# A change to a kernel

A Trainium2 kernel in raw Bass. Each change is traced through the code before it is run; then its result is given, and at the end why.

## The inputs

The reference program's inputs, by name, type and shape:

~~~text
x: float32 [6250, 256]
src: int32 [100000]
dst: int32 [100000]
edge_attr_64: float32 [100000, 64]
L0_gnn_W1: float32 [256, 576]
L0_gnn_b1: float32 [256]
L0_gnn_W2: float32 [256, 256]
L0_gnn_b2: float32 [256]
L0_gnn_W_ih: float32 [768, 256]
L0_gnn_b_ih: float32 [768]
L0_gnn_W_hh: float32 [768, 256]
L0_gnn_b_hh: float32 [768]
L1_gnn_W_u: float32 [8, 256]
L1_gnn_b_u: float32 [8]
L1_gnn_W_v: float32 [8, 256]
~~~

## The kernel

This version passes the check below. Parts that the changes do not touch are left out, as marked.

~~~python
import concourse.bass as bass
from concourse import mybir
from contextlib import ExitStack
F32 = mybir.dt.float32
I32 = mybir.dt.int32
BF16 = mybir.dt.bfloat16
ALU = mybir.AluOpType
ACT = mybir.ActivationFunctionType
AX = mybir.AxisListType
P = 128
N, E, H, ED, NH = 6250, 100000, 256, 64, 8
NB = -(-N // P)
NP = NB * P
PAD = NP - 1
HALF = 8
GROUP = 2 * HALF
NG = -(-E // (P * GROUP))
NT = NG * GROUP
NTX = NT + 2 * GROUP
HC = H // P
CH = 7
CQ = NT // CH
UNR = 7
NI = NB // UNR
NTAB = 2
SROWS = NP + 5 * P
SPIECE = SROWS // P // (NI - 1) * (H + 1)
UW = H + 1
XW = H + NH
XT = 880
XG = XT // GROUP
XC = 8
XQ = XT // XC
BT = NB + 1
EPS = 1e-5
SLOPE = 0.2
LOW = -1e30
NSPLIT = 3
WIN = 2
PACK = 4
# ... lines 41 to 46 stand in the diff
assert NB == NG
assert XT >= NT + 2 * NB - 2 and XT % GROUP == 0 and XT == XC * XQ and XQ <= P and GROUP % (PAIR * PACK) == 0
assert NB % UNR == 0 and NT % CH == 0
def flat(ap):
    return ap.rearrange("p o n -> p (o n)")
def nth(i, j):
    return i * UNR + (j + 1)
def pipeline(engine, stages):
    def one_pass(i, first):
        for j in range(UNR):
            for behind, stage in stages:
                if j >= behind:
                    stage(i, j - behind)
                elif not first:
                    stage(i - 1, UNR + j - behind)
    one_pass(0, True)
    with engine.Fori(1, NI) as i:
        one_pass(i, False)
    for j in range(UNR, UNR + max(behind for behind, _ in stages)):
        for behind, stage in stages:
            if 0 <= j - behind < UNR:
                stage(NI - 1, j - behind)
class Mem:
    def __init__(self, nc, stack, prefix=""):
        self.nc, self.stack, self.prefix, self.sems = nc, stack, prefix, []
    def sb(self, name, shape, dt=F32):
        return self.stack.enter_context(self.nc.sbuf_tensor(self.prefix + name, shape, dt))
    def ps(self, name, shape, dt=F32):
        return self.stack.enter_context(self.nc.psum_tensor(self.prefix + name, shape, dt))
    def sem(self, name):
        self.sems.append(self.stack.enter_context(self.nc.semaphore(self.prefix + name)))
        return self.sems[-1]
    def clear_sems(self):
        with self.nc.Block() as block:
            @block.gpsimd
            def _(pool):
# ... lines 83 to 86 left out
    def link(self, instruction):
        self.n += 1
        instruction.then_inc(self.sem, 1)
        self.engine.wait_ge(self.sem, self.base + self.n)
# ... lines 91 to 94 left out
def running_sums(nc, chain, a, b, width):
    d = 1
    while d < width:
        chain.link(nc.vector.tensor_copy(b[:, 0:d], a[:, 0:d]))
        chain.link(nc.vector.tensor_tensor(b[:, d:width], a[:, d:width], a[:, 0:width - d], ALU.add))
        a, b, d = b, a, 2 * d
    return a
def split_float(nc, chain, source, rest, parts):
    chain.link(nc.vector.tensor_copy(parts[0], source))
    chain.link(nc.vector.tensor_tensor(rest, source, parts[0], ALU.subtract))
    chain.link(nc.vector.tensor_copy(parts[1], rest))
    chain.link(nc.vector.tensor_tensor(parts[2], rest, parts[1], ALU.subtract))
def unpack(nc, word):
    return [nc.s_assert_within((word // 64 ** n) % 64, 0, NB - 1,
                               skip_runtime_bounds_check_because="a rank is below the number of nodes") for n in range(PACK)]
# ... lines 110 to 115 left out
def setup_phase(nc, K, D, A):
# ... lines 117 to 121 left out
    with ExitStack() as st:
# ... lines 123 to 152 left out
        ones = m.sb("ones", [P, P])
# ... lines 154 to 158 left out
        before = m.sb("before", [CQ, CH])
# ... lines 160 to 179 left out
        sums = [m.sb(f"sums{i}", [P, NB]) for i in range(2)]
# ... lines 181 to 197 left out
        crossed = [m.sb(f"crossed{i}", [P, NB]) for i in range(2)]
# ... lines 199 to 208 left out
        odd = m.sb("odd", [P, NB])
# ... lines 210 to 226 left out
        w1_in, weights_in, bias_in = m.sem("w1_in"), m.sem("weights_in"), m.sem("bias_in")
        consts, masks, floats, rows_out = m.sem("consts"), m.sem("masks"), m.sem("floats"), m.sem("rows_out")
        dst_out = m.sem("dst_out")
        turned, kept, dve_step = m.sem("turned"), m.sem("kept"), m.sem("dve_step")
        x_in = [m.sem(f"x_in{j}") for j in range(UNR)]
        x_turned, xT_ready, ab_done = m.sem("x_turned"), m.sem("xT_ready"), m.sem("ab_done")
        a_ready, b_ready, parts_ready = m.sem("a_ready"), m.sem("b_ready"), m.sem("parts_ready")
# ... lines 234 to 243 left out
        first_jobs, jobs = [], []
        for o in range(HC):
# ... lines 246 to 249 left out
            jobs.append((w1c2[:, o, :], K["W1cT"][:, cols]))
        for o in range(3 * HC):
            for k in range(HC):
                jobs.append((whh[:, o, k * P:(k + 1) * P], K["WhhT"][:, k, o * P:(o + 1) * P]))
                jobs.append((wih[:, o, k * P:(k + 1) * P], wihT[:, k, o * P:(o + 1) * P]))
        jobs += [(wuv[:, k * P:(k + 1) * P], K["WuvT"][:, k, :]) for k in range(HC)]
        FJ, JOBS = len(first_jobs), len(first_jobs) + len(jobs)
# ... lines 257 to 265 left out
        def _(sp):
# ... lines 267 to 273 left out
                sp.dma_start(rawi[name][0:tail, CH - 1, :],
                             e[whole:whole + tail * P].rearrange("(q p) -> q p", p=P)).then_inc(sem, 16)
                sp.dma_start(rawi[name][tail:tail + 1, CH - 1, 0:rest],
                             e[whole + tail * P:E].rearrange("(q p) -> q p", q=1)).then_inc(sem, 16)
            sp.wait_ge(consts, 1)
            load_edges("dst", dst_in)
            sp.wait_ge(consts, 2)
            e = A["dst"]
            sp.dma_start(previ[0:1, 0, 1:P], e[0:P - 1].rearrange("(q p) -> q p", q=1)).then_inc(prev_in, 16)
            sp.dma_start(previ[1:CQ, 0, :], e[P - 1:CQ * P - 1].rearrange("(q p) -> q p", p=P)).then_inc(prev_in, 16)
            sp.dma_start(previ[:, 1:CH - 1, :],
                         e[CQ * P - 1:whole - 1].rearrange("(c q p) -> q c p", q=CQ, p=P)).then_inc(prev_in, 16)
            sp.dma_start(previ[0:tail, CH - 1, :],
                         e[whole - 1:whole + tail * P - 1].rearrange("(q p) -> q p", p=P)).then_inc(prev_in, 16)
            sp.dma_start(previ[tail:tail + 1, CH - 1, 0:rest + 1],
                         e[whole + tail * P - 1:E].rearrange("(q p) -> q p", q=1)).then_inc(prev_in, 16)
            sp.wait_ge(consts, 3)
            load_edges("src", src_in)
            sp.dma_start(w1[:, :, :], A["W1"].rearrange("(o p) k -> p o k", p=P)).then_inc(w1_in, 16)
            for b in range(UNR):
                sp.dma_start(xs[:, b, :], A["x"][b * P:(b + 1) * P, :]).then_inc(x_in[b], 16)
            def table_part(n, source):
                sp.dma_start(D["EX"][:, n * P:(n + 1) * P].rearrange("(c q) p -> q c p", q=CQ), source).then_inc(x_table_out, 16)
            sp.wait_ge(marked, 1)
            table_part(0, prev[:, :, :])
            table_part(1, rawf["src"][:, :, :])
            table_part(2, rawf["dst"][:, :, :])
            def load_x(b):
                count = min(P, N - b * P)
                sp.wait_ge(x_turned, b - UNR + 1)
                sp.dma_start(xs[0:count, b % UNR, :], A["x"][b * P:b * P + count, :]).then_inc(x_in[b % UNR], 16)
            def store_a(b):
                sp.wait_ge(a_ready, b + 1)
                sp.dma_start(D["A"][b * P:(b + 1) * P, :], a_rows[:, b % UNR, :]).then_inc(a_out[b % UNR], 16)
            for b in range(NB + 3):
                if b + UNR < NB:
# ... lines 310 to 323 stand in the diff
            sp.wait_ge(x_keys_ready, 1)
            sp.dma_start(D["lo_rows"].rearrange("(c q) p -> q c p", q=XQ), xlo[:, :, :]).then_inc(x_out, 16)
            sp.dma_start(D["flag_rows"].rearrange("(c q) p -> q c p", q=XQ), xrows[:, :, 0:P]).then_inc(x_out, 16)
            sp.wait_ge(x_keys_ready, 2)
            sp.dma_start(D["keys"].rearrange("k (c q) -> (k c) q", q=XQ), xkeysT[:, :]).then_inc(x_out, 16)
            sp.wait_ge(x_out, 48)
            for j in range(UNR):
                sp.wait_ge(a_out[j], 16 * NI)
        @blk.gpsimd
        def _(pool):
            for mat in (K["ident"], next_node, next_block):
                nc.gpsimd.memset(mat[:, :], 0.0).then_inc(masks, 1)
            for mat in (K["before"], upto, under):
                nc.gpsimd.memset(mat[:, :], 1.0).then_inc(masks, 1)
            nc.gpsimd.iota(node_i[:, :], pattern=[[P, NB]], base=0, channel_multiplier=1).then_inc(masks, 1)
            nc.gpsimd.iota(column_i[:, :], pattern=[[1, P]], base=0, channel_multiplier=0).then_inc(masks, 1)
            nc.gpsimd.iota(xnum_i[:, :], pattern=[[XQ, XC]], base=0, channel_multiplier=1).then_inc(masks, 1)
            pool.wait_ge(masks, 9)
            for mat, op, fill, base, step, sign in ((K["ident"], ALU.not_equal, 1.0, 0, -1, 1), (K["before"], ALU.is_gt, 0.0, 0, -1, 1),
                                                    (upto, ALU.is_ge, 0.0, 0, 1, -1), (under, ALU.is_gt, 0.0, 0, 1, -1),
                                                    (next_node, ALU.not_equal, 1.0, 1, -1, 1),
                                                    (next_block, ALU.not_equal, 1.0, 1 - P, -P, 1)):
                nc.gpsimd.affine_select(out=mat[:, :], in_=mat[:, :], compare_op=op, fill=fill, base=base,
                                        pattern=[[step, P]], channel_multiplier=sign).then_inc(masks, 1)
            pool.wait_ge(tiles_ready, 1)
            pool.wait_ge(dst_out, 32)
            pool.indirect_dma_start(first_rows[:, :], None, D["dst_rows"],
                                    bass.IndirectOffsetOnAxis(ap=first_tile_i[:, 0:1], axis=0)).then_inc(first_in, 16)
            for b in range(NB):
                if b % UNR == 0 and b >= KEPT * UNR:
                    pool.wait_ge(rows_done, b // UNR - KEPT + 1)
                pool.indirect_dma_start(rows[:, b % (KEPT * UNR), :], None, D["dst_rows"],
                                        bass.IndirectOffsetOnAxis(ap=tile_i[:, b:b + 1], axis=0)).then_inc(rows_in[b // UNR], 16)
            pool.wait_ge(x_mapped, 1)
            pool.wait_ge(x_table_out, 48)
            for c in range(XC):
# ... lines 360 to 373 left out
        def _(act):
# ... lines 375 to 381 left out
            act.dma_start(D["B"][NP:NP + P, :], zeros[:, 0:NSPLIT * H // 2].bitcast(BF16)).then_inc(rows_out, 16)
            act.dma_start(K["bgate"][:, 0:3 * H], A["b_ih"].partition_broadcast(P)).then_inc(bias_in, 16)
            act.dma_start(bhh[:, :], A["b_hh"][0:2 * H].partition_broadcast(P)).then_inc(bias_in, 16)
            act.dma_start(K["bgate"][:, 3 * H:4 * H], A["b_hh"][2 * H:3 * H].partition_broadcast(P)).then_inc(bias_in, 16)
            act.dma_start(K["bu"][:, :], A["b_u"].partition_broadcast(P)).then_inc(bias_in, 16)
            with nc.allow_non_contiguous_dma(reason="256 words over the partitions"):
                act.dma_start(b2col[:, :], A["b2"].rearrange("(o p) -> p o", p=P)).then_inc(bias_in, 16)
            def clear_sums(t, piece):
                v = D[f"S{t}"].rearrange("n w -> (n w)").rearrange("(p r w) -> p r w", p=P, w=SPIECE)
                act.dma_start(v[:, piece, :].rearrange("p (k w) -> p k w", w=ZW),
                              zeros[:, :].unsqueeze(1).to_broadcast([P, SPIECE // ZW, ZW])).then_inc(tables_clear, 16)
            def keep_job(n, target):
                act.wait_ge(turned, n + 1)
                rows_n, cols_n = target.shape
                nc.scalar.copy(target, psJ[n % 2][0:rows_n, 0:cols_n]).then_inc(kept, 1)
            def keep_xT(b):
                act.wait_ge(x_turned, b + 1)
                nc.scalar.copy(xT[:, b % FEW, :], psX[b % 2][:, 0:H]).then_inc(xT_ready, 1)
            def keep(b):
                act.wait_ge(b_ready, b + 1)
                if b >= UNR:
                    act.wait_ge(a_out[b % UNR], 16 * (b // UNR))
                nc.scalar.copy(a_rows[:, b % UNR, :], psA[b % 4][:, 0:H]).then_inc(a_ready, 1)
                if b >= RING:
                    act.wait_ge(b_out[b % RING], 16 * (b // RING))
                nc.scalar.copy(parts[:, b % RING, 0:H], b_rows[:, b % FEW, :]).then_inc(hi_ready, 1)
            def keep_mid(b):
                act.wait_ge(rest_ready, b + 1)
                nc.scalar.copy(parts[:, b % RING, H:2 * H], b_rest[:, b % FEW, :]).then_inc(mid_ready, 1)
            for n, (_, target) in enumerate(first_jobs):
                keep_job(n, target)
            pieces = NTAB * PIECES
            for b in range(NB + 4):
                if b < NB:
                    keep_xT(b)
                if 2 <= b < NB + 2:
# ... lines 418 to 423 stand in the diff
                if b == 5:
                    act.wait_ge(ask, 6)
                    act.dma_start(D["loc_rows"][0:NT, :].rearrange("(c q) p -> q c p", q=CQ), loc16[:, :, :]).then_inc(loc_out, 16)
                    act.dma_start(D["loc_rows"][NT:NTX, :], locpad[:, :]).then_inc(loc_out, 16)
                if b == 8:
                    act.wait_ge(ask, 7)
                    act.dma_start(D["blocks"].rearrange("(c n) o -> c (n o)", c=CH), word_i[:, :]).then_inc(words_out, 16)
# ... lines 431 to 438 stand in the diff
            act.wait_ge(rows_out, 48)
            act.wait_ge(loc_out, 32)
            act.wait_ge(words_in, 16)
        @blk.tensor
        def _(pe):
            def turn(source, target):
                nrows, ncols = source.shape
                return nc.tensor.transpose(target[0:ncols, 0:nrows], source, K["ident"][0:nrows, 0:nrows])
            def turn_job(n, source):
                if n >= 2:
                    pe.wait_ge(kept, n - 1)
                turn(source, psJ[n % 2]).then_inc(turned, 1)
            def turn_x(b):
                if b >= 2:
                    pe.wait_ge(xT_ready, b - 1)
                pe.wait_ge(x_in[b % UNR], 16 * (b // UNR + 1))
                for k in range(HC):
                    t = nc.tensor.transpose(psX[b % 2][:, k * P:(k + 1) * P], xs[:, b % UNR, k * P:(k + 1) * P], K["ident"][:, :])
                t.then_inc(x_turned, 1)
            def project(b):
                pe.wait_ge(xT_ready, b + 1)
                if b >= 4:
                    pe.wait_ge(a_ready, b - 3)
                for k in range(HC):
                    t = nc.tensor.matmul(psA[b % 4][:, :], xT[:, b % FEW, k * P:(k + 1) * P], W1abT[:, k, :],
                                         start=(k == 0), stop=(k == HC - 1))
                t.then_inc(ab_done, 1)
            pe.wait_ge(masks, 15)
            pe.wait_ge(ask, 1)
            for c in range(CH):
                nc.tensor.matmul(psR[:, 0:NB], hotp[:, c, :], hotb[:, c, :], start=(c == 0), stop=(c == CH - 1))
            for c in range(CH):
                t = nc.tensor.matmul(psK[0:BT, 0:1], less[:, c, :], ones[0:CQ, 0:1], start=(c == 0), stop=(c == CH - 1))
            t.then_inc(answer, 1)
            pe.wait_ge(ask, 2)
            nc.tensor.matmul(psR[:, 0:NB], upto[:, :], hist[:, :], start=True, stop=False)
            nc.tensor.matmul(psR[:, 0:NB], ones[:, :], sums[1][:, :], start=False, stop=True).then_inc(answer, 1)
            pe.wait_ge(ask, 3)
            for c in range(4):
                turn(fresh[:, c, :], psR[:, c * CQ:(c + 1) * CQ])
            for c in range(4, CH):
                t = turn(fresh[:, c, :], psK[:, (c - 4) * CQ:(c - 3) * CQ])
            t.then_inc(answer, 1)
            pe.wait_ge(w1_in, 16)
            for n, (source, _) in enumerate(first_jobs):
                turn_job(n, source)
            pe.wait_ge(kept, FJ)
            for b in range(NB + 1):
                if b < NB:
                    turn_x(b)
                if b >= 1:
                    project(b - 1)
                if b == 1:
                    pe.wait_ge(ask, 4)
                    for c in range(CH):
                        bank, at = (psR, c) if c < 4 else (psK, c - 4)
                        t = nc.tensor.matmul(bank[0:CQ, at * P:(at + 1) * P], freshT[:, c * CQ:(c + 1) * CQ], upto[:, :], start=True, stop=True)
                    t.then_inc(answer, 1)
                if b == 3:
                    pe.wait_ge(ask, 5)
                    nc.tensor.matmul(psR[0:CQ, 0:CH], under[0:CQ, 0:CQ], total[:, :], start=True, stop=False)
                    nc.tensor.matmul(psR[0:CQ, 0:CH], ones[0:CQ, 0:CQ], before[:, :], start=False, stop=True).then_inc(answer, 1)
                if b == 5:
                    pe.wait_ge(ask, 6)
                    turn(block[:, :], psK[:, 3 * CQ:4 * CQ]).then_inc(answer, 1)
                if b == 7:
                    pe.wait_ge(ask, 7)
                    for c in range(4):
                        turn(rawf["src"][:, c, :], psR[:, c * CQ:(c + 1) * CQ])
                    for c in range(4, CH):
                        t = turn(rawf["src"][:, c, :], psK[:, (c - 4) * CQ:(c - 3) * CQ])
                    t.then_inc(answer, 1)
                if b == 9:
# ... lines 512 to 517 stand in the diff
                    nc.tensor.matmul(psK[:, 1:NB], next_block[:, :], edges_to[:, 0:NB - 1], start=True, stop=True).then_inc(answer, 1)
                if b == SHIFT_AT + 1:
                    pe.wait_ge(ask, 10)
                    nc.tensor.matmul(psR[:, 0:NB], upto[:, :], any_in[:, :], start=True, stop=False)
                    nc.tensor.matmul(psR[:, 0:NB], ones[:, :], sums[1][:, :], start=False, stop=True)
                    nc.tensor.matmul(psK[:, 0:1], ones[:, :], sums[0][:, NB - 1:NB], start=True, stop=True).then_inc(answer, 1)
                if b == SHIFT_AT + 4:
                    pe.wait_ge(ask, 11)
                    for c in range(XC):
                        t = turn(xrows[:, c, P:2 * P], (psR if c < 4 else psK)[:, c % 4 * XQ:(c % 4 + 1) * XQ])
                    t.then_inc(answer, 1)
                if b == SHIFT_AT + 7:
                    pe.wait_ge(ask, 12)
                    for c in range(XC):
                        t = turn(xrows[:, c, 2 * P:3 * P], (psR if c < 4 else psK)[:, c % 4 * XQ:(c % 4 + 1) * XQ])
                    t.then_inc(answer, 1)
# ... lines 534 to 545 stand in the diff
                for k in range(HC):
                    t = nc.tensor.matmul(psJ[(JOBS + n) % 2][:, 0:HALF3], stationary[k], wihT[:, k, cols], start=(k == 0), stop=(k == HC - 1))
                t.then_inc(turned, 1)
        @blk.vector
        def _(dve):
            c = Chain(dve, dve_step)
            link = c.link
            def add_bias(b):
                if b >= FEW:
                    dve.wait_ge(rest_ready, b - FEW + 1)
                dve.wait_ge(ab_done, b + 1)
                nc.vector.tensor_tensor(b_rows[:, b % FEW, :], psA[b % 4][:, H:2 * H], bias1[:, :], ALU.add).then_inc(b_ready, 1)
            def leave_rest(b):
                if b >= FEW:
                    dve.wait_ge(parts_ready, b - FEW + 1)
                dve.wait_ge(hi_ready, b + 1)
                nc.vector.tensor_tensor(b_rest[:, b % FEW, :], b_rows[:, b % FEW, :], parts[:, b % RING, 0:H], ALU.subtract).then_inc(rest_ready, 1)
            def leave_low(b):
                dve.wait_ge(mid_ready, b + 1)
                nc.vector.tensor_tensor(parts[:, b % RING, 2 * H:3 * H], b_rest[:, b % FEW, :], parts[:, b % RING, H:2 * H],
                                        ALU.subtract).then_inc(parts_ready, 1)
            def passes(first, last):
                for b in range(first, last + 1):
                    if 1 <= b < NB + 1:
                        add_bias(b - 1)
                    if 3 <= b < NB + 3:
                        leave_rest(b - 3)
                    if b >= 5:
                        leave_low(b - 5)
            nc.vector.memset(rawi["dst"][:, :, :], PAD).then_inc(consts, 1)
            link(nc.vector.memset(previ[:, :, :], PAD))
            nc.vector.memset(previ[0:1, 0, 0:1], -1).then_inc(consts, 1)
            nc.vector.memset(rawi["src"][:, :, :], PAD).then_inc(consts, 1)
            nc.vector.memset(minus[:, :], -1.0)
            nc.vector.memset(padrow[:, :], float(PAD))
            nc.vector.memset(locpad[:, :], 0.0)
            nc.vector.memset(ones[:, :], 1.0)
            nc.vector.memset(K["eps"][:, :], EPS)
            nc.vector.memset(K["neghalf"][:, :], -0.5)
            nc.vector.memset(K["srcT"][:, NT:NTX], float(PAD))
            nc.vector.memset(K["blocks"][:, :], 0)
            nc.vector.memset(zeros[:, :], 0.0)
            dve.wait_ge(masks, 9)
            nc.vector.tensor_copy(xnum[:, :], xnum_i[:, :])
            nc.vector.tensor_copy(node[:, :], node_i[:, :])
            link(nc.vector.tensor_copy(column[:, :], column_i[:, :]))
            nc.vector.tensor_scalar(K["winid"][:, 0:1], node[:, 0:1], 0.0, None, ALU.add)
            nc.vector.tensor_scalar(K["winid"][:, 1:2], node[:, 0:1], float(P), None, ALU.add)
            nc.vector.tensor_scalar(K["spare"][:, :], node[:, 0:1], float(NP), None, ALU.add)
            nc.vector.tensor_scalar(limit[:, :], node[:, 0:1], float(P), None, ALU.mult)
            dve.wait_ge(dst_in, 48)
            nc.vector.tensor_copy(rawf["dst"][:, :, :], rawi["dst"][:, :, :]).then_inc(floats, 1)
            nc.vector.tensor_scalar(hi_i[:, :], rawi["dst"][:, :, 0], 7, None, ALU.arith_shift_right)
            link(nc.vector.tensor_scalar(lo_i[:, :], rawi["dst"][:, :, 0], P - 1, None, ALU.bitwise_and))
            nc.vector.tensor_copy(hi[:, :], hi_i[:, :])
            link(nc.vector.tensor_copy(lo[:, :], lo_i[:, :]))
            nc.vector.tensor_tensor(less[:, :, :], column[0:CQ, 0:BT].unsqueeze(1).to_broadcast([CQ, CH, BT]),
                                    hi[:, :].unsqueeze(2).to_broadcast([CQ, CH, BT]), ALU.is_gt)
            nc.vector.tensor_tensor(hotp[:, :, :], column[0:CQ, :].unsqueeze(1).to_broadcast([CQ, CH, P]),
                                    lo[:, :].unsqueeze(2).to_broadcast([CQ, CH, P]), ALU.is_equal)
            nc.vector.tensor_tensor(hotb[:, :, :], column[0:CQ, 0:NB].unsqueeze(1).to_broadcast([CQ, CH, NB]),
                                    hi[:, :].unsqueeze(2).to_broadcast([CQ, CH, NB]), ALU.is_equal).then_inc(ask, 1)
            dve.wait_ge(src_in, 48)
            nc.vector.tensor_copy(rawf["src"][:, :, :], rawi["src"][:, :, :]).then_inc(floats, 1)
            dve.wait_ge(prev_in, 80)
            link(nc.vector.tensor_copy(prev[:, :, :], previ[:, :, :]))
            dve.wait_ge(answer, 1)
# ... lines 613 to 621 stand in the diff
            link(nc.vector.tensor_tensor(fresh[:, :, :], rawf["dst"][:, :, :], prev[:, :, :], ALU.not_equal))
            dve.wait_ge(answer, 2)
            link(nc.vector.tensor_scalar(tile[:, :], psR[:, 0:NB], -1.0, 0.0, ALU.add, ALU.max))
            link(nc.vector.tensor_scalar(tile_i[:, :], tile[:, :], 1.0, None, ALU.add))
            dve.sem_inc(tiles_ready, 1)
            nc.vector.tensor_scalar(prev[:, :, :], fresh[:, :, :], LOW, None, ALU.mult).then_inc(marked, 1)
            dve.sem_inc(ask, 1)
            dve.wait_ge(answer, 3)
            nc.vector.tensor_copy(freshT[:, 0:4 * CQ], psR[:, 0:4 * CQ])
            nc.vector.tensor_copy(freshT[:, 4 * CQ:NT], psK[:, 0:3 * CQ]).then_inc(ask, 1)
            dve.wait_ge(bias_in, 96)
            nc.vector.tensor_copy(b2cols[:, :, :], b2col[:, :].unsqueeze(2).to_broadcast([P, HC, P])).then_inc(b2_ready, 1)
            nc.vector.tensor_tensor(K["bgate"][:, 0:2 * H], K["bgate"][:, 0:2 * H], bhh[:, :], ALU.add)
            passes(0, 1)
            dve.wait_ge(answer, 4)
            nc.vector.tensor_copy(count[:, 0:4, :], psR[0:CQ, :].rearrange("q (c p) -> q c p", p=P))
            link(nc.vector.tensor_copy(count[:, 4:CH, :], psK[0:CQ, 0:3 * P].rearrange("q (c p) -> q c p", p=P)))
            link(nc.vector.tensor_copy(total[:, :], count[:, :, P - 1]))
            link(nc.vector.tensor_copy(run[0][:, :], total[:, :]))
            run_to = running_sums(nc, c, run[0], run[1], CH)
            nc.vector.tensor_tensor(before[:, :], run_to[:, :], total[:, :], ALU.subtract).then_inc(ask, 1)
            passes(2, 3)
            dve.wait_ge(answer, 5)
            link(nc.vector.tensor_copy(total[:, :], psR[0:CQ, 0:CH]))
            link(nc.vector.tensor_tensor(rank0[:, :], total[:, :], fresh[:, :, 0], ALU.add))
            link(nc.vector.tensor_scalar(rank0_i[:, :], rank0[:, :], -1.0, None, ALU.add))
            link(nc.vector.tensor_scalar(hi_i[:, :], rank0_i[:, :], 7, None, ALU.arith_shift_right))
            link(nc.vector.tensor_scalar(block[:, :], hi_i[:, :], float(NB - 1), None, ALU.min))
            link(nc.vector.tensor_scalar(shift[:, :], block[:, :], -float(P), -1.0, ALU.mult, ALU.add))
            link(nc.vector.tensor_tensor(shift[:, :], shift[:, :], total[:, :], ALU.add))
            link(nc.vector.tensor_tensor(count[:, :, :], count[:, :, :], shift[:, :].unsqueeze(2).to_broadcast([CQ, CH, P]), ALU.add))
            nc.vector.tensor_copy(loc16[:, :, :], count[:, :, :]).then_inc(ask, 1)
            passes(4, 5)
            dve.wait_ge(answer, 6)
            link(nc.vector.tensor_copy(blockT[:, :, :], psK[0:CH, 3 * CQ:4 * CQ].rearrange("c (n k) -> c n k", k=PACK)))
            link(nc.vector.tensor_copy(word[:, :], blockT[:, :, PACK - 1]))
            for k in reversed(range(PACK - 1)):
                link(nc.vector.scalar_tensor_tensor(word[:, :], word[:, :], 64.0, blockT[:, :, k], ALU.mult, ALU.add))
            nc.vector.tensor_copy(word_i[:, :], word[:, :]).then_inc(ask, 1)
            passes(6, 7)
            dve.wait_ge(answer, 7)
            nc.vector.tensor_copy(K["srcT"][:, 0:4 * CQ], psR[:, 0:4 * CQ])
            link(nc.vector.tensor_copy(K["srcT"][:, 4 * CQ:NT], psK[:, 0:3 * CQ]))
            dve.wait_ge(first_in, 16)
            link(nc.vector.tensor_scalar(first_rows[:, :], first_rows[:, :], limit[0:BT, 0:1], None, ALU.is_lt))
            link(nc.vector.tensor_reduce(part_of[:, :], first_rows[:, :], AX.X, ALU.add))
            nc.vector.tensor_scalar(spread[:, 0, :], K["ident"][0:BT, 0:BT], first_tile[:, 0:1], None, ALU.mult)
            nc.vector.tensor_scalar(spread[:, 1, :], K["ident"][0:BT, 0:BT], part_of[:, 0:1], None, ALU.mult).then_inc(ask, 1)
            passes(8, 9)
            dve.wait_ge(answer, 8)
            link(nc.vector.tensor_scalar(whole[:, :], psR[:, BT:2 * BT], float(P), None, ALU.is_equal))
            nc.vector.tensor_tensor(begin_tile[:, :], psR[:, 0:BT], whole[:, :], ALU.add)
            link(nc.vector.scalar_tensor_tensor(begin_lane[:, :], whole[:, :], -float(P), psR[:, BT:2 * BT], ALU.mult, ALU.add))
            nc.vector.tensor_tensor(tiles_of[:, :], begin_tile[:, 1:BT], begin_tile[:, 0:NB], ALU.subtract)
            link(nc.vector.tensor_tensor(holds[:, :], begin_lane[:, 1:BT], begin_lane[:, 0:NB], ALU.subtract))
            link(nc.vector.scalar_tensor_tensor(holds[:, :], tiles_of[:, :], float(P), holds[:, :], ALU.mult, ALU.add))
            nc.vector.tensor_scalar(holds[:, :], holds[:, :], 0.0, None, ALU.is_gt)
            link(nc.vector.tensor_scalar(whole[:, 0:NB], begin_lane[:, 1:BT], 0.0, None, ALU.is_gt))
            link(nc.vector.tensor_tensor(tiles_of[:, :], tiles_of[:, :], whole[:, 0:NB], ALU.add))
            link(nc.vector.tensor_tensor(tiles_of[:, :], tiles_of[:, :], holds[:, :], ALU.mult))
            passes(10, 10)
            link(nc.vector.tensor_copy(odd_i[:, :], tiles_of[:, :]))
# ... lines 684 to 693 stand in the diff
            nc.vector.tensor_tensor(limits[:, :], offset[:, :], tiles_of[:, :], ALU.add)
            link(nc.vector.tensor_reduce(xblock[:, :], xhot[:, :, :], AX.X, ALU.add))
            link(nc.vector.tensor_tensor(offset[:, :], begin_tile[:, 0:NB], offset[:, :], ALU.subtract))
            def count_rows(k):
                at, held = slice(k * UNR, (k + 1) * UNR), slice(k % KEPT * UNR, (k % KEPT + 1) * UNR)
                dve.wait_ge(rows_in[k], 16 * UNR)
                link(nc.vector.tensor_tensor(rows[:, held, :], rows[:, held, :], node[:, at].unsqueeze(2).to_broadcast([P, UNR, P]), ALU.is_le))
                link(nc.vector.tensor_reduce(within[:, at], rows[:, held, :], AX.X, ALU.add))
                dve.sem_inc(rows_done, 1)
            def choose(values, target):
                link(nc.vector.tensor_tensor(xhot[:, :, :], column[0:XQ, 0:NB].unsqueeze(1).to_broadcast([XQ, XC, NB]),
                                             xblock[:, :].unsqueeze(2).to_broadcast([XQ, XC, NB]), ALU.is_equal))
                link(nc.vector.tensor_tensor(xhot[:, :, :], xhot[:, :, :], values[0:XQ, :].unsqueeze(1).to_broadcast([XQ, XC, NB]), ALU.mult))
                link(nc.vector.tensor_reduce(target[:, :], xhot[:, :, :], AX.X, ALU.add))
            choose(limits, xlimit)
            passes(12, 12)
            count_rows(0)
            choose(offset, xtile)
            link(nc.vector.scalar_tensor_tensor(xlow[:, :], xlimit[:, :], -1.0, xnum[0:XQ, :], ALU.add, ALU.min))
            link(nc.vector.tensor_tensor(xtile[:, :], xtile[:, :], xlow[:, :], ALU.add))
            nc.vector.tensor_scalar(xtile_i[:, :], xtile[:, :], 0.0, None, ALU.max).then_inc(x_mapped, 1)
            passes(13, 13)
            count_rows(1)
            nc.vector.tensor_scalar(xkeys[:, 0, :], xblock[:, :], float(NB - 1), None, ALU.min)
            link(nc.vector.tensor_tensor(xreal[:, :], xnum[0:XQ, :], xlimit[:, :], ALU.is_lt))
            nc.vector.tensor_scalar(xlow[:, :], xblock[:, :], -float(NB), None, ALU.add)
            link(nc.vector.tensor_scalar(xlimit[:, :], xreal[:, :], -1.0, -LOW, ALU.add, ALU.mult))
            link(nc.vector.tensor_tensor(xlow[:, :], xlow[:, :], xreal[:, :], ALU.mult))
            link(nc.vector.tensor_scalar(xlow[:, :], xlow[:, :], float(P), float(NP), ALU.mult, ALU.add))
            for k in range(2, NB // UNR):
                count_rows(k)
                passes(12 + k, 12 + k)
            passes(12 + NB // UNR, SHIFT_AT - 1)
            link(nc.vector.tensor_scalar(begin[:, :], tile[:, :], float(P), None, ALU.mult))
            link(nc.vector.tensor_tensor(edges_to[:, :], begin[:, :], within[:, :], ALU.add))
            dve.sem_inc(ask, 1)
# ... lines 730 to 738 left out
            link(nc.vector.scalar_tensor_tensor(absent[:, :], psR[:, 0:NB], -1.0, node[:, :], ALU.mult, ALU.add))
            link(nc.vector.tensor_scalar(absent[:, :], absent[:, :], present[:, 0:1], None, ALU.add))
            link(nc.vector.scalar_tensor_tensor(place[:, :], psR[:, 0:NB], -1.0, absent[:, :], ALU.add, ALU.subtract))
            link(nc.vector.tensor_tensor(place[:, :], place[:, :], any_in[:, :], ALU.mult))
# ... lines 743 to 771 left out
def layer0_phase(nc, K, D, A):
    with ExitStack() as st:
# ... lines 774 to 819 left out
        ones = m.sem("ones")
# ... lines 821 to 828 left out
        def _(sp):
# ... lines 830 to 903 left out
        def _(pool):
# ... lines 905 to 939 left out
        def _(pe):
# ... lines 941 to 1000 left out
        def _(act):
# ... lines 1002 to 1004 left out
            act.wait_ge(ones, 1)
# ... lines 1006 to 1021 left out
        def _(dve):
# ... lines 1023 to 1025 left out
            def compare(chain, g, h, part):
# ... lines 1027 to 1036 left out
                if part == 2:
                    chain.link(nc.vector.tensor_tensor(earlier[:, :, :], same[h % 2][:, :, :],
                                                       K["before"][:, :].unsqueeze(1).to_broadcast([P, HALF, P]), ALU.mult))
                if part == 3:
                    chain.link(nc.vector.tensor_reduce(dup[:, :], earlier[:, :, :], AX.X, ALU.max))
                if part == 4:
                    chain.link(nc.vector.tensor_scalar(togo[:, :], ids, -1.0, K["spare"][:, 0:1], ALU.mult, ALU.add))
                    chain.link(nc.vector.tensor_tensor(togo[:, :], togo[:, :], dup[:, :], ALU.mult))
                    nc.vector.tensor_tensor(sink[h % 2][:, :], togo[:, :], ids, ALU.add).then_inc(sink_ready, 1)
            nc.vector.memset(hid[:, :, :], 1.0).then_inc(ones, 1)
# ... lines 1047 to 1052 left out
            with dve.Fori(0, NG) as g:
# ... lines 1054 to 1080 left out
                assert chain.n == PER
        phase.close()
        m.clear_sems()
def nodes_phase(nc, K, D, A):
    with ExitStack() as st:
        m = Mem(nc, st, "nd_")
        sums = m.sb("sums", [P, NTAB, UNR, UW])
# ... lines 1088 to 1120 left out
        def _(sp):
            def load(row, j, count=P):
                for t in range(NTAB):
                    sp.dma_start(sums[:, t, j, :], D[f"S{t}"][bass.ds(row, P), :]).then_inc(loaded[j], 16)
# ... lines 1125 to 1147 left out
        def _(pool):
# ... lines 1149 to 1152 left out
            def deviation(i, j):
# ... lines 1154 to 1157 left out
                nc.gpsimd.tensor_scalar(shift[:, j, :], moments[:, j, 0:1], -1.0, None, ALU.mult).then_inc(var_ready, 1)
                pool.wait_ge(var_ready, i * (3 * UNR) + (3 * j + 3))
                nc.gpsimd.tensor_tensor(shift[:, j, :], shift[:, j, :], rstd[:, j, :], ALU.mult).then_inc(rstd_ready, 1)
            pipeline(pool, [(3, deviation), (2, mix)])
        @block.tensor
        def _(pe):
            def turn_sums(i, j):
                pe.wait_ge(sumsT_ready, i * UNR + j)
                pe.wait_ge(loaded[j], i * (16 * (NTAB + 2)) + 16 * (NTAB + 2))
                for k in range(HC):
                    for t in range(NTAB):
                        last = nc.tensor.matmul(psT[:, k * P:(k + 1) * P], sums[:, t, j, k * P:(k + 1) * P], K["ident"][:, :],
                                                start=(t == 0), stop=(t == NTAB - 1))
                last.then_inc(sums_turned, 1)
            def gates(i, j):
                pe.wait_ge(gates_kept, i * UNR + max(j - 1, 0))
                pe.wait_ge(sumsT_ready, nth(i, j))
                for target, cols in ((psRZ[j % 2][:, :], slice(0, 2 * H)), (psN[j % 2][:, 0:H], slice(2 * H, 3 * H))):
                    for k in range(HC):
                        t = nc.tensor.matmul(target, sumsT[:, j, k * P:(k + 1) * P], K["WcT"][:, k, cols],
# ... lines 1178 to 1194 left out
        def _(act):
# ... lines 1196 to 1214 left out
        def _(dve):
            def start(i, j):
                dve.wait_ge(loaded[j], i * (16 * (NTAB + 2)) + 16 * (NTAB + 2))
                nc.vector.tensor_tensor(count[:, j:j + 1], sums[:, 0, j, H:UW], sums[:, 1, j, H:UW], ALU.add).then_inc(counted, 1)
                dve.wait_ge(counted, nth(i, j))
                nc.vector.scalar_tensor_tensor(addend[:, j, 0:2 * H], K["b2ih"][:, 0:2 * H], count[:, j:j + 1], hidden[:, j, 0:2 * H],
                                               ALU.mult, ALU.add)
                nc.vector.scalar_tensor_tensor(addend[:, j, 2 * H:3 * H], K["b2ih"][:, 2 * H:3 * H], count[:, j:j + 1],
                                               K["bgate"][:, 2 * H:3 * H], ALU.mult, ALU.add).then_inc(addend_ready, 1)
# ... lines 1224 to 1228 left out
            def candidate(i, j):
                dve.wait_ge(gates_open, nth(i, j))
                nc.vector.tensor_tensor(rz[:, j, 0:H], rz[:, j, 0:H], hidden[:, j, 2 * H:3 * H], ALU.mult).then_inc(reset_done, 1)
                dve.wait_ge(reset_done, nth(i, j))
                nc.vector.tensor_tensor(cand[:, j, :], cand[:, j, :], rz[:, j, 0:H], ALU.add).then_inc(cand_ready, 1)
            def update(i, j):
                dve.wait_ge(mixed, i * (2 * UNR) + 2 * (j + 1))
                nc.vector.tensor_tensor(tmp[:, j, :], tmp[:, j, :], rz[:, j, H:2 * H], ALU.mult).then_inc(held, 1)
# ... lines 1237 to 1248 left out
def layer1_phase(nc, K, D, A, O):
    with ExitStack() as st:
# ... lines 1251 to 1273 left out
        ones = m.sb("ones", [NH, P])
# ... lines 1275 to 1330 left out
        def _(sp):
# ... lines 1332 to 1355 left out
        def _(pool):
# ... lines 1357 to 1374 left out
        def _(pe):
# ... lines 1376 to 1395 left out
            def body(g, r, first, last):
# ... lines 1397 to 1401 left out
                nc.tensor.matmul(psE[:, SHRINK:SHRINK + NH], ones[:, :], drops[:, :], start=True, stop=True).then_inc(carries_turned, 1)
# ... lines 1403 to 1421 left out
        def _(act):
# ... lines 1423 to 1445 left out
        def _(dve):
# ... lines 1447 to 1455 left out
            def take_scores(g, r, c):
# ... lines 1457 to 1461 left out
                nc.vector.scalar_tensor_tensor(score[r][:, :, :], score[r][:, :, :], SLOPE, score[r][:, :, :],
                                               ALU.mult, ALU.max).then_inc(scores_ready, 1)
            def local_max(g, r, c):
# ... lines 1465 to 1469 left out
                nc.vector.tensor_tensor(ends[:, :, :], tile_of[:, :].unsqueeze(1).to_broadcast([P, 2, GROUP]),
                                        local[:, 0:P:P - 1].unsqueeze(2).to_broadcast([P, 2, GROUP]), ALU.mult).then_inc(ends_ready, 1)
# ... lines 1472 to 1488 left out
            for k in reversed(range(PACK - 1)):
                link(nc.vector.scalar_tensor_tensor(word[:, :], word[:, :], 64.0, xb[:, :, k, 0], ALU.mult, ALU.add))
# ... lines 1491 to 1494 left out
            nc.vector.memset(ones[:, :], 1.0)
# ... lines 1496 to 1508 left out
            nc.vector.tensor_scalar(stays[:, :], goes_on[:, :], -1.0, 1.0, ALU.mult, ALU.add)
# ... lines 1510 to 1514 left out
            def body(g, r, first, last):
# ... lines 1516 to 1534 left out
                nc.vector.tensor_scalar(drops[:, :], K["ident"][0:NH, 0:NH], drop[:, 0:1], None, ALU.mult).then_inc(carries_ready, 1)
# ... lines 1536 to 1539 left out
                c.link(nc.vector.tensor_tensor(picked[:, :, :], psM[:, CARRY:CARRY + 2 * GROUP].rearrange("p (n t) -> p n t", n=2),
                                               tile_of[:, :].unsqueeze(1).to_broadcast([P, 2, GROUP]), ALU.mult))
# ... lines 1542 to 1545 left out
                if not first:
                    dve.wait_ge(shrink_ready, g + 1)
                    c.link(nc.vector.tensor_scalar(factor[:, :], shrink[:, :], goes_on[:, bass.ds(g - 1, 1)], stays[:, bass.ds(g - 1, 1)],
                                                   ALU.mult, ALU.add))
# ... lines 1550 to 1553 left out
                if not first:
                    rows = acc[:, bass.ds(blocks[0], 1), :].rearrange("p o (n h) -> p (o n) h", h=NH)
                    dve.wait_ge(acc_done, g * PAIRS)
                    c.link(nc.vector.tensor_tensor(rows, rows, factor[:, :].unsqueeze(1).to_broadcast([P, XW // NH, NH]), ALU.mult))
                dve.wait_ge(weights_ready, g + 1)
                for q in range(4):
# ... lines 1560 to 1562 left out
                    nc.vector.tensor_tensor(f3, f3, w3, ALU.mult).then_inc(weighted, 1)
# ... lines 1564 to 1574 left out
                else:
                    assert c.n == steps["every"] or last
            groups(dve, body)
            dve.wait_ge(acc_done, XT // PAIR)
def output_phase(nc, K, D, A, O):
    with ExitStack() as st:
# ... lines 1581 to 1592 left out
        assert ends[-1] == NB
# ... lines 1594 to 1598 left out
        def _(sp):
# ... lines 1600 to 1609 left out
        def _(pool):
# ... lines 1611 to 1622 left out
        def _(act):
# ... lines 1624 to 1629 left out
        def _(dve):
# ... lines 1631 to 1634 left out
            def divide(u):
                f = acc[:, part(u), 0:H].rearrange("p b (n h) -> p b n h", h=NH)
                nc.vector.tensor_tensor(f, f, den[:, part(u), :].unsqueeze(2).to_broadcast([P, ends[u + 1] - ends[u], H // NH, NH]),
                                        ALU.mult).then_inc(divided, 1)
            def shifts(u):
                dve.wait_ge(rooted, u + 1)
                nc.vector.scalar_tensor_tensor(shift[:, part(u)], moments[:, part(u), 0], -1.0, rstd[:, part(u)],
                                               ALU.mult, ALU.mult).then_inc(shift_ready, 1)
# ... lines 1643 to 1681 left out
        K.update({"before": n.sb("before", [P, P]), "spare": n.sb("spare", [P, 1]),
                  "srcT": n.sb("srcT", [P, NTX]), "blocks": n.sb("blocks", [1, PACKED], I32),
                  "W1cT": n.sb("W1cT", [2 * ED, H]), "WcT": n.sb("WcT", [P, HC, 3 * H]), "b2ih": n.sb("b2ih", [P, 3 * H]),
                  "WhhT": n.sb("WhhT", [P, HC, 3 * H]), "WuvT": n.sb("WuvT", [P, HC, 2 * NH]),
                  "bgate": n.sb("bgate", [P, 4 * H]), "bu": n.sb("bu", [P, NH])})
# ... lines 1687 to 1721 left out
~~~

## The check

Each version is built for the chip and then run in the instruction-level simulator with its race detector on. The run must end, and the outputs must be finite and agree with the reference within bounds. A version can fail by a data race, a semaphore race, a deadlock, NaN or inf, wrong values, a read of memory that it has not written, or a refusal by the build. The simulator fills memory that was never written with NaN and refuses most reads of bytes that still belong to an earlier tile.

## Change 1, to the kernel above

~~~diff
--- before.py
+++ after.py
@@ -41,6 +41,7 @@
 PACKED = NTX // PACK
 PAIR = 2
 SHIFT_AT = 22
+JOBS_AT = 13
 XPACKED = XT // (PAIR * PACK)
 assert NB + 1 < 64 and NTX % PACK == 0
 assert SROWS // P % (NI - 1) == 0
@@ -310,14 +311,14 @@
                     load_x(b + UNR)
                 if b >= 3:
                     store_a(b - 3)
-                if b == 8:
+                if b == 0:
                     for n in range(2):
                         sp.dma_start(w1c2[:, :, n * ED:(n + 1) * ED],
                                      A["W1"][:, 2 * H:2 * H + ED].rearrange("(o p) k -> p o k", p=P)).then_inc(weights_in, 16)
                     sp.dma_start(whh[:, :, :], A["W_hh"].rearrange("(o p) k -> p o k", p=P)).then_inc(weights_in, 16)
-                if b == 12:
+                if b == 2:
                     sp.dma_start(wih[:, :, :], A["W_ih"].rearrange("(o p) k -> p o k", p=P)).then_inc(weights_in, 16)
-                if b == 16:
+                if b == 4:
                     sp.dma_start(w2[:, :, :], A["W2"].rearrange("(o p) k -> p o k", p=P)).then_inc(weights_in, 16)
                     sp.dma_start(wuv[0:NH, :], A["W_u"]).then_inc(weights_in, 16)
                     sp.dma_start(wuv[NH:2 * NH, :], A["W_v"]).then_inc(weights_in, 16)
@@ -418,6 +419,9 @@
                     keep(b - 2)
                 if b >= 4:
                     keep_mid(b - 4)
+                if b == JOBS_AT:
+                    for n, (_, target) in enumerate(jobs):
+                        keep_job(FJ + n, target)
                 for n in range(pieces):
                     if b == 6 + n * 36 // pieces:
                         clear_sums(n // PIECES, n % PIECES)
@@ -431,8 +435,6 @@
                 if b == 14:
                     act.wait_ge(words_out, 16)
                     act.dma_start(K["blocks"][0:1, 0:NT // PACK], D["blocks"].rearrange("n o -> o n")).then_inc(words_in, 16)
-            for n, (_, target) in enumerate(jobs):
-                keep_job(FJ + n, target)
             for n, (_, _, target) in enumerate(products):
                 keep_job(JOBS + n, target)
             act.wait_ge(tables_clear, 16 * NTAB * PIECES)
@@ -512,6 +514,12 @@
                     pe.wait_ge(ask, 8)
                     nc.tensor.matmul(psR[:, 0:2 * BT], ones[0:BT, :], spread[:, :, :].rearrange("p n b -> p (n b)"),
                                      start=True, stop=True).then_inc(answer, 1)
+                if b == JOBS_AT:
+                    pe.wait_ge(weights_in, 112)
+                    pe.wait_ge(a_ready, b - 1)
+                    for n, (source, _) in enumerate(jobs):
+                        turn_job(FJ + n, source)
+                    pe.wait_ge(kept, JOBS)
                 if b == SHIFT_AT:
                     pe.wait_ge(ask, 9)
                     nc.tensor.matmul(psR[:, 0:NB], next_node[:, :], edges_to[:, :], start=True, stop=True)
@@ -534,12 +542,8 @@
                 if b == SHIFT_AT + 10:
                     pe.wait_ge(ask, 13)
                     turn(xkeys[:, :, :].rearrange("q k c -> q (k c)"), psR).then_inc(answer, 1)
-            pe.wait_ge(weights_in, 112)
             pe.wait_ge(b2_ready, 1)
             pe.wait_ge(a_ready, NB)
-            for n, (source, _) in enumerate(jobs):
-                turn_job(FJ + n, source)
-            pe.wait_ge(kept, JOBS)
             for n, (stationary, cols, _) in enumerate(products):
                 if n >= 2:
                     pe.wait_ge(kept, JOBS + n - 1)
@@ -613,9 +617,7 @@
             link(nc.vector.tensor_scalar(first_tile[:, :], psK[0:BT, 0:1], -1.0, 0.0, ALU.add, ALU.max))
             nc.vector.tensor_scalar(first_tile_i[:, :], first_tile[:, :], 1.0, None, ALU.add)
             def prefix(values):
-                link(nc.vector.tensor_copy(sums[0][:, :], values))
-                total_to = running_sums(nc, c, sums[0], sums[1], NB)
-                assert total_to is sums[0]
+                link(nc.vector.tensor_tensor_scan(sums[0][:, :], ones[:, 0:NB], values, 0.0, ALU.mult, ALU.add))
                 nc.vector.tensor_tensor(sums[1][:, :], sums[0][:, :], values, ALU.subtract).then_inc(ask, 1)
             link(nc.vector.tensor_copy(hist[:, :], psR[:, 0:NB]))
             prefix(hist[:, :])
@@ -684,10 +686,9 @@
             link(nc.vector.tensor_scalar(odd_i[:, :], odd_i[:, :], 1, None, ALU.bitwise_and))
             link(nc.vector.tensor_copy(odd[:, :], odd_i[:, :]))
             link(nc.vector.tensor_tensor(odd[:, :], odd[:, :], tiles_of[:, :], ALU.add))
-            link(nc.vector.tensor_copy(crossed[0][:, :], odd[:, :]))
-            upto_block = running_sums(nc, c, crossed[0], crossed[1], NB)
+            upto_block, offset = crossed
+            link(nc.vector.tensor_tensor_scan(upto_block[:, :], ones[:, 0:NB], odd[:, :], 0.0, ALU.mult, ALU.add))
             passes(11, 11)
-            offset = crossed[1] if upto_block is crossed[0] else crossed[0]
             nc.vector.tensor_tensor(xhot[:, :, :], upto_block[0:XQ, :].unsqueeze(1).to_broadcast([XQ, XC, NB]),
                                     xnum[0:XQ, :].unsqueeze(2).to_broadcast([XQ, XC, NB]), ALU.is_le)
             link(nc.vector.tensor_tensor(offset[:, :], upto_block[:, :], odd[:, :], ALU.subtract))
~~~

### Trace

1. The hunks in order.
   - Constants: `JOBS_AT = 13`.
   - SP: loads of `w1c2`/`whh` move from b == 8 to 0, `wih` from 12 to 2, `w2`/`wuv` from 16 to 4 (`weights_in`).
   - ACT: the `keep_job(FJ + n, target)` loop moves from after the block loop to b == 13 (`turned`, `kept`, `psJ`). The old trailing loop goes.
   - PE: `turn_job(FJ + n, source)` moves to b == 13, with waits `weights_in` 112, `a_ready` b - 1 and `kept` JOBS. The old copies of these go, but `b2_ready` and `a_ready` NB stay.
   - DVE `prefix`: a copy and `running_sums` become one `tensor_tensor_scan` on `sums[0]`.
   - DVE `crossed`: the same, with `upto_block, offset = crossed`.

2. `weights_in`. Two `w1c2` loads, `whh`, `wih`, `w2` and two `wuv` loads make 7 DMAs, and 7 × 16 = 112. The wait asks for the full count, so partial completions of several DMAs cannot meet it early. SP reaches b == 4 after `load_x(11)` (`x_turned` 5) and `store_a(1)` (`a_ready` 2). Both come from PE and ACT passes well before 13, so the wait is satisfiable.

3. Do the earlier loads overwrite something still live? At b == 8 SP had passed `store_a(5)`, hence `a_ready` 6, hence DVE `passes(6, 7)`. At b == 0 nothing of the kind is implied. This matters only if `whh`, `wih`, `w2`, `wuv` or `w1c2` are views of early temporaries. Their declarations are left out. Every printed use is under its own name, and the printed declarations use separate `m.sb` tensors. No printed line shows an overlap, though the point is not proved.

4. `turned`/`kept` counts. PE order is first jobs 0..FJ-1, jobs FJ..JOBS-1, products from JOBS, and ACT follows the same order. For job n, PE waits `kept` n - 1 before reusing `psJ[n % 2]`, so job n - 2 has been copied. ACT waits `turned` n + 1. Products 0 and 1 have no `kept` wait of their own; `pe.wait_ge(kept, JOBS)` now runs at b == 13, earlier in the same queue. It also covers `wihT` before the products read it. `w2` is covered by 112, and the `b2_ready` wait remains. The counts close.

5. Is PE's `a_ready` 12 at b == 13 reachable? ACT at b == 13 runs `keep_xT(13)`, `keep(11)`, `keep_mid(9)`, then the jobs.
   - `keep_xT(13)` needs `x_turned` 14, from `turn_x(13)`, which PE issues before its jobs.
   - `keep(11)` needs `b_ready` 12, from `add_bias(11)` in `passes(12, 12)`, which needs `ab_done` 12 from `project(11)`. It makes `a_ready` exactly 12.
   - `keep_mid(9)` needs `rest_ready` 10, from `leave_rest(9)` in the same DVE pass, which needs `hi_ready` 10 from `keep(9)` at ACT b == 11.
   - That pass also runs `leave_low(7)`, which needs `mid_ready` 8 from ACT b == 11.
   
   No link asks for anything behind the jobs.

6. Can a side queue close a cycle? If RING is at most 11, `keep(11)` waits `b_out`. The printed SP and ACT loops hold no store of B, and the Pool tail is left out. If Pool issues it after `x_mapped`, DVE must reach that increment. Between `passes(12, 12)` and it stand `count_rows(0)`, which needs Pool gathers, and `choose(offset, xtile)`. Neither waits on PE or ACT. `a_out[4]` for `keep(11)` comes from `store_a(4)`. DVE `passes(13, 13)` needs `ab_done` 13 (`project(12)`, before the jobs), `hi_ready` 11 and `mid_ready` 9, both issued before ACT's jobs. PE `ask` 9 is first waited on at b == 22. No cycle.

7. PSUM for the jobs. `psA` is four full banks (512 fp32 each), `psR` and `psK` span 512 and 384 or more columns, and `psX` is two buffers. If `psX` takes two banks, the eight are full, so `psJ` would share some. Which ones?
   - Not `psR`/`psK`: the first jobs run before PE waits `ask` 4, while DVE may still copy `freshT` from both.
   - Sharing `psX` would make the old `a_ready` NB wait unnecessary, because `project(NB - 1)` already waits `xT_ready` NB. That wait points to `psA`.

8. Which of `psA`? Before the jobs at b == 13, `project(12)` wrote `psA[0]`, and its readers `add_bias(12)` and `keep(12)` may come later. `psA[1]`, `psA[2]` and `psA[3]` held blocks 9, 10 and 11. `a_ready` 12 means `keep(11)` is complete, and it waited `b_ready` 12, so both the ACT and DVE reads of those three banks are over. Jobs in `psA[2:4]` are therefore safe; jobs in `psA[0]` would destroy block 12. The declaration is left out. The b - 1 threshold frees exactly the two newest consumed banks, which fits `psA[2:4]`. After the jobs, `kept` JOBS precedes `project(14)` into `psA[2]`, so the return is ordered as well.

9. What if `psJ` shares `psX`? `turn_x(13)` fills `psX[1]`, and `keep_xT(13)` stands before `keep(11)` on ACT, so PE's `a_ready` 12 covers it before the jobs, although `project(12)` waits only `xT_ready` 13. That would not race, and step 7 speaks against the sharing. The doubt about where `psJ` lies stays as probability.

10. Bank traffic during the jobs. ACT copies `psJ[n % 2]` while PE turns into the other buffer. DVE may read `psA[0]` for `add_bias(12)`, a different bank from the jobs under step 8. The PSUM page of the Trainium skill names two engines in one bank and quadrant as the collision, and the printed waits keep them apart.

11. The scan in `prefix`. With `ones[:, 0:NB]`, `values`, initial 0.0, mult then add, the state is 1·state + value, an inclusive running sum over 49 columns. `ones` is [P, P] and was set to 1.0 on this queue many linked instructions earlier. Both inputs are fp32 in SBUF starting at partition 0, so the quadrant hang described by the Trainium skill's VectorE page does not arise. `hist` is linked before it, and the scan is linked before the subtract into `sums[1]`.

12. Which buffer did the old sum end in? For width 49, d = 1, 2, 4, 8, 16, 32 gives six swaps, which end in the first buffer. The old assert agrees. PE's reads of `sums[1]` and `sums[0][:, NB - 1:NB]` see the same contents.

13. `crossed`. The same parity made `upto_block` `crossed[0]` and `offset` `crossed[1]`, the new unpacking. `odd` is linked before the scan, and the scan before the `xhot` compare. `offset` is first written by its own linked subtract, so `crossed[1]` needs no earlier writer. The values are small whole numbers, exact in fp32. The chain counts itself in `self.n`, so fewer links shift no printed constant.

14. Weighing. No printed line gives a deadlock, miscount or wrong value. The riskiest new access is the job transposes into `psJ` in mid-loop, closed by `pe.wait_ge(a_ready, b - 1)` and `pe.wait_ge(kept, JOBS)` provided `psJ` is the upper half of `psA`. The second risk is an unseen overlap of the early weight loads. Either would appear as a data race. The forecast is a pass.

Verdict before the run: it passes the check (chance of passing: 77 in 100).

### Result

The version passed the check. It also gave the right result on a Trainium2 chip.

## Why change 1 passed

A near version deadlocked:

~~~text
DeadlockException: Deadlock detected!
simulate(): machine quiescent with 7 timeline(s) still parked — deadlock:
  Core 0: PE waits for ACT, ACT waits for PE.
  The program has branches, so an instruction said to be still to come may never run.
  Core 0: PE is stuck at I-1475 (EventSemaphore, just before kernel.py:448): su_a_ready (Sem155) is 19 and must be >= 20. ACT I-904 (TensorCopy, kernel.py:405) would add 1, but comes 2 instructions after I-901, where ACT is stuck; 29 more instructions would add to it.
[cut]
~~~

From that version to this one:

~~~diff
--- before.py
+++ after.py
@@ -42,5 +42,5 @@
 PAIR = 2
 SHIFT_AT = 22
-JOBS_AT = 20
+JOBS_AT = 13
 XPACKED = XT // (PAIR * PACK)
 assert NB + 1 < 64 and NTX % PACK == 0
@@ -312,12 +312,12 @@
                 if b >= 3:
                     store_a(b - 3)
-                if b == 4:
+                if b == 0:
                     for n in range(2):
                         sp.dma_start(w1c2[:, :, n * ED:(n + 1) * ED],
                                      A["W1"][:, 2 * H:2 * H + ED].rearrange("(o p) k -> p o k", p=P)).then_inc(weights_in, 16)
                     sp.dma_start(whh[:, :, :], A["W_hh"].rearrange("(o p) k -> p o k", p=P)).then_inc(weights_in, 16)
-                if b == 6:
+                if b == 2:
                     sp.dma_start(wih[:, :, :], A["W_ih"].rearrange("(o p) k -> p o k", p=P)).then_inc(weights_in, 16)
-                if b == 8:
+                if b == 4:
                     sp.dma_start(w2[:, :, :], A["W2"].rearrange("(o p) k -> p o k", p=P)).then_inc(weights_in, 16)
                     sp.dma_start(wuv[0:NH, :], A["W_u"]).then_inc(weights_in, 16)
@@ -420,5 +420,5 @@
                 if b >= 4:
                     keep_mid(b - 4)
-                if b == JOBS_AT + 1:
+                if b == JOBS_AT:
                     for n, (_, target) in enumerate(jobs):
                         keep_job(FJ + n, target)
@@ -517,5 +517,5 @@
                 if b == JOBS_AT:
                     pe.wait_ge(weights_in, 112)
-                    pe.wait_ge(a_ready, b)
+                    pe.wait_ge(a_ready, b - 1)
                     for n, (source, _) in enumerate(jobs):
                         turn_job(FJ + n, source)
~~~

The riskiest point is the mid-loop exchange between PE and ACT, since each runs its own queue in order. At PE b == 13, `pe.wait_ge(a_ready, b - 1)` asks for 12. ACT reaches 12 at `keep(11)` in its own trip 13, after `keep_xT(13)`. That needs `x_turned` 14, and `turn_x(13)` stands before the wait on PE. ACT then takes the jobs in the same trip, so `kept` can advance.

The near version waited for `a_ready` 20 at PE b == 20. That is `keep(19)`, in ACT trip 21, behind `keep_xT(21)`, which needs `turn_x(21)`, behind PE's wait. The message shows the value at 19 and ACT stopped at I-901, ahead of I-904. That I-901 belongs to `keep_xT(21)` is likely. Lowering only the threshold would have left ACT's jobs in trip 21, and `turn_job` stuck on `kept` (not run).

Trip 13 also makes the lower threshold plausible for PSUM. The newest block, 12, lies in `psA[0]`, whereas block 19 at trip 20 lies in `psA[3]`. If `psJ` shares `psA[2:4]`, 12 suffices at 13 but 19 would not at 20. The declaration of `psJ` is left out. The deciding rule, each queue waiting in its own order, comes from the code and the message.

The trace in hindsight. The forecast was right. Step 5 decided it: the chain behind `a_ready` 12 ends at `turn_x(13)` and `project(11)`, both ahead of PE's job block. Step 8 is false where it says the threshold "frees exactly the two newest consumed banks": `a_ready` 12 covers blocks 9, 10 and 11, hence three banks, `psA[1]`, `psA[2]` and `psA[3]`. Steps 7 to 10 placed `psJ` by inference, and step 3 left the overlap of early weight loads open, both on left-out declarations. Step 6 rested on an unseen Pool tail. The pass shows no fault from them in the simulator, and the chip run gave the right result; neither prints where `psJ` lies. Steps 11 to 13 hold on recount, with six swaps for 49 columns.

To carry over. When a block of paired work moves into the middle of a pipelined loop, find the trip in which the other engine makes the awaited count. Check that everything that trip waits for first is issued before the new wait, and that both engines place the block in trips that agree.
